# A change to a kernel

A Trainium2 kernel in raw Bass. Each change is traced through the code before it is run; then its result is given, and at the end why.

## The inputs

From the reference program:

~~~python
kernel_name = 'mk_metaformer_d2_conv_nhwc256_r2_0e1d6f'
~~~

The reference program's inputs, by name, type and shape:

~~~text
x: float32 [4, 32, 32, 128]
L0_conv_v_w: float32 [128, 256]
L0_conv_v_b: float32 [256]
L0_conv_qd_w: float32 [128, 144]
L0_conv_qd_b: float32 [144]
L0_conv_qs_w: float32 [128, 72]
L0_conv_qw_w: float32 [128, 72]
L0_conv_qw_b: float32 [72]
L0_conv_out_w: float32 [256, 128]
L0_conv_out_b: float32 [128]
L0_conv_prior: float32 [1, 1, 1, 1, 9, 2]
L0_conv_dscale: float32 [1, 1, 1, 8, 1, 1]
L0_ffn_gate_w: float32 [128, 8]
L0_ffn_gate_b: float32 [8]
L0_ffn_w1: float32 [8, 128, 512]
L0_ffn_b1: float32 [8, 512]
L0_ffn_w2: float32 [8, 512, 128]
L0_ffn_b2: float32 [8, 128]
L1_conv_Wqkv: float32 [128, 384]
L1_conv_bqkv: float32 [384]
L1_conv_rpb: float32 [8, 13, 13]
L1_conv_Wproj: float32 [128, 128]
L1_conv_bproj: float32 [128]
L1_ffn_gate_w: float32 [128, 8]
L1_ffn_gate_b: float32 [8]
L1_ffn_w1: float32 [8, 128, 512]
L1_ffn_b1: float32 [8, 512]
L1_ffn_w2: float32 [8, 512, 128]
L1_ffn_b2: float32 [8, 128]
~~~

## The kernel

This version passes the check below. Parts that the changes do not touch are left out, as marked.

~~~python
from contextlib import ExitStack
import numpy as np
import concourse.bass as bass
from concourse import mybir
ALU = mybir.AluOpType
ACT = mybir.ActivationFunctionType
AX = mybir.AxisListType
F32 = mybir.dt.float32
I32 = mybir.dt.int32
U32 = mybir.dt.uint32
P = 128
B, H, W, D = 4, 32, 32, 128
TILE_ROWS = P // W
TB = H // TILE_ROWS
NT = B * TB
G, C, K = 8, 32, 9
GK = G * K
CORNERS = 4
DG = G - 1
NQ = DG
QJ = K
PATCH = CORNERS * C
PADM = W + 1
PATCHES = H * W + PADM
MAX_SCALE = 6.0
CORNER_AT = [0, 1, W, W + 1]
VW, OFFW = G * C, GK * 4
E, F = 8, 512
FC = F // P
CAPACITY = -(-5 * B * H * W // (4 * E))
BIGGEST = float(np.finfo(np.float32).max)
NH, HD, WIN = 8, 16, 7
BLK = 4
NB = W // BLK
KW = BLK + WIN - 1
KK = KW * KW
HALO = WIN // 2
PH = H + 2 * HALO
RING = 1
QRING = 4
LEAD = TB + 1
PLEAD = 2
SRING = 4
MADE = 3
PLACES = ("norm", "turn", "offsets", "places", "corners")
class Steps:
    def __init__(self, sem, names):
        self.sem, self.names, self.at = sem, names.split(), 0
    def begin(self, eng, begun=0):
        eng.sem_inc(self.sem, (2 + begun) * len(self.names))
    def step(self, name):
        assert self.names[self.at] == name, (self.names[self.at], name)
        self.at = (self.at + 1) % len(self.names)
        return self.sem, 1
    def done(self, name, turn):
        return self.sem, turn * len(self.names) + (2 * len(self.names) + self.names.index(name) + 1)
    def all(self, turn):
        return self.done(self.names[-1], turn)
class Landed:
    def __init__(self, sem, dmas=1, ahead=1):
        self.sem, self.dmas, self.ahead = sem, dmas, ahead
    def begin(self, eng, begun=0):
        eng.sem_inc(self.sem, 16 * self.dmas * (self.ahead + begun))
    def one(self):
        return self.sem, 16
    def through(self, turn):
        return self.sem, turn * (16 * self.dmas) + (1 + self.ahead) * 16 * self.dmas
def build(nc, x, v_w, v_b, qd_w, qd_b, qs_w, qw_w, qw_b, out_w, out_b, prior, dscale,
# ... lines 69 to 71 left out
    with ctx:
        def sb(name, shape, dt=F32):
            return ctx.enter_context(nc.sbuf_tensor(name, shape, dt))
        def sem(name):
            return ctx.enter_context(nc.semaphore(name))
        def bank(name):
            return ctx.enter_context(nc.psum_tensor(name, [P, 512], F32))
        patches = nc.dram_tensor("patches", (B * G * PATCHES, PATCH), F32, kind="Internal").ap()
        vpad = nc.dram_tensor("vpad", (B * PH, PH, D), F32, kind="Internal").ap()
        X = sb("X", [P, NT, D])
# ... lines 82 to 87 left out
        heads = sb("heads", [P, NH])
        dec = sb("dec", [P, E])
        wv = sb("wv", [D, VW])
        wo = sb("wo", [D, OFFW])
        vb = sb("vb", [P, VW])
        ob = sb("ob", [P, OFFW])
        pr = sb("pr", [P, K * 2])
        ow = sb("ow", [P, 2, D])
        rows = sb("rows", [1, 2, D])
        w1 = [sb(f"w1_{n}", [D, E, F]) for n in range(2)]
        w2 = [sb(f"w2_{n}", [P, E * FC, D]) for n in range(2)]
        b1 = [sb(f"b1_{n}", [P, E * FC]) for n in range(2)]
        b2 = [sb(f"b2_{n}", [E, D]) for n in range(2)]
        gw = [sb(f"gw_{n}", [D, E]) for n in range(2)]
        gb = [sb(f"gb_{n}", [P, E]) for n in range(2)]
        taken = [sb(f"taken_{n}", [P, E]) for n in range(2)]
        wqkv = sb("wqkv", [D, 3 * D])
        bq = sb("bq", [P, 2])
        bv = sb("bv", [P, D])
        wp = sb("wp", [P, NH, D])
        bias = sb("bias", [P, 3, 3, KK])
        rank = sb("rank", [P, SRING, GK], U32)
        wq = sb("wq", [P, SRING, GK * CORNERS])
        spot = sb("spot", [P, SRING, 3, K])
        st_p, mv_p = sb("st_p", [P, NT, 6]), sb("mv_p", [P, NT, 2])
        rs_p = sb("rs_p", [P, NT])
        got = sb("got", [P, NQ, QJ * PATCH])
        ranks = sb("ranks", [P, NQ, QJ], U32)
        tent = sb("tent", [P, 2, K, W])
        made = sb("made", [P, MADE, H * W])
        v_dense = sb("v_dense", [P, NT, C])
        summed = sb("summed", [P, VW])
        summed_T = sb("summed_T", [P, 2, P])
        st_m, mv_m, sd_m, rs_m = sb("st_m", [P, 6]), sb("mv_m", [P, 2]), sb("sd_m", [P, 2]), sb("rs_m", [P, 1])
        st_q, mv_q, sd_q, rs_q = sb("st_q", [P, 6]), sb("mv_q", [P, 2]), sb("sd_q", [P, 2]), sb("rs_q", [P, 1])
        xn_q, xt_q = sb("xn_q", [P, D]), sb("xt_q", [D, P])
        xn_m = [sb(f"xn_m{n}", [P, D]) for n in range(2)]
        xt_m = [sb(f"xt_m{n}", [D, P]) for n in range(2)]
        route_b = [sb(f"route{n}", [P, 7, E]) for n in range(2)]
        small = [sb(f"small{n}", [P, 6]) for n in range(2)]
        gate_T = [sb(f"gate_T{n}", [E, P]) for n in range(2)]
        share = [sb(f"share{n}", [P, D]) for n in range(2)]
        hid = sb("hid", [P, 2, FC, P])
        acc = sb("acc", [P, D])
        fin = sb("fin", [P, 3, D])
        QT = sb("QT", [P, QRING, NB, BLK * BLK])
        KT = sb("KT", [P, RING * PH, PH])
        vt = sb("vt", [P, D])
        soft = sb("soft", [P, 4, NB])
        turns = sb("turns", [P, 1024])
        qbd = turns[:, :].rearrange("p (j h q) -> p j h q", j=NB, h=NH)
        spread = turns[:, :].rearrange("p (c q) -> p c q", c=TB)
        PT = sb("PT", [P, NB, P])[:, :, :]
        OT = sb("OT", [P, NH, P])[:, :, :]
        OT_of = OT.rearrange("p h (a k w) -> p (h a) k w", a=BLK, k=2)
        vwin = sb("vwin", [P, NB, D])[:, :, :]
        prob = sb("prob", [P, NB, KK])[:, :, :]
        arena = sb("arena", [P, 4 * D + VW + OFFW + 17 * GK])
        cut = [0]
        def part(n):
            cut[0] += n
            return arena[:, cut[0] - n:cut[0]]
        xn_p, xt_p = part(D), part(P)
        xn_o, xt_o = part(D), part(P)
        vsb, osb = part(VW), part(OFFW)
        sg = part(GK)
        pp, fl, fr, fr0, tmp = (part(2 * GK) for _ in range(5))
        wlin = part(4 * GK)
        wyw = part(2 * GK)
        pint = wyw.bitcast(I32)
        first_xn = got[:, 3, :].rearrange("p (t d) -> p t d", t=LEAD)
        first_xt = got[:, 4, :].rearrange("p (t d) -> p t d", t=LEAD)
        first_vs = got[:, 1:3, :].rearrange("p q f -> p (q f)").rearrange("p (t f) -> p t f", f=VW)
        zeros = got[:, 0, 0:PATCHES]
        Z = [bank("Z0"), bank("Z1")]
        Y = [bank("Y0"), bank("Y1")]
        M = bank("M")
        N = [bank("N0"), bank("N1")]
        CV = bank("CV")
        RB = [CV, M]
        ALL = [*Z, *Y, M, *N, CV]
        x_in = [sem(f"x_in{part}") for part in range(2)]
        first_in = sem("first_in")
        place_in = sem("place_in")
        first_out = sem("first_out")
        const_in = sem("const_in")
        rpb_in = sem("rpb_in")
        edges_out = sem("edges_out")
        zeros_out = sem("zeros_out")
        zeros_set = sem("zeros_set")
        values_out = Landed(sem("values_out"), CORNERS)
        v_out = Landed(sem("v_out"), TILE_ROWS)
        v_in = Landed(sem("v_in"), KW)
        y_out = Landed(sem("y_out"))
        got_q = [Landed(sem(f"got_{q}"), QJ, ahead=0) for q in range(NQ)]
        setup = sem("setup")
        val_v = Steps(sem("val_v"), "xn vals dense")
        val_s = Steps(sem("val_s"), "xT")
        val_t = Steps(sem("val_t"), "xT vals")
        place_v = Steps(sem("place_v"), "xn offs e1 sig off pos clamp spot spotw int flt "
                        "above floor frac frac0 in0 in1 w0 w1 wy wq flc lin rank")
        place_s = Steps(sem("place_s"), "xT exp")
        place_t = Steps(sem("place_t"), "xT offs")
        dense_v = Steps(sem("dense_v"), "apart weigh m0 m1 m2 m3 m4 m5 m6 m7 m8")
        dense_s = Steps(sem("dense_s"), "abs tent s0 s1 out")
        dense_t = Steps(sem("dense_t"), "k0 k1 k2 k3 k4 k5 k6 k7 k8 look")
        ts = range(LEAD)
        first_v = Steps(sem("first_v"), " ".join([f"xn{t}" for t in ts] + [f"vals{t} dense{t}" for t in ts]))
        first_s = Steps(sem("first_s"), " ".join(f"xT{t}" for t in ts))
        first_t = Steps(sem("first_t"), " ".join([f"xT{t}" for t in ts] + [f"vals{t}" for t in ts]))
        measured = sem("measured")
        gath_g = Steps(sem("gath_g"), "c0 c1")
        conv_v = Steps(sem("conv_v"), " ".join(f"m{q} r{q}" for q in range(NQ)) + " add")
        conv_t = Steps(sem("conv_t"), "T proj")
        conv_s = Steps(sem("conv_s"), "T")
        route_v = [Steps(sem(f"route{n}_v"), "stats aggr eps rstd xn lg max neg eqd first hot rsum pos taken "
                         "kept gate") for n in range(2)]
        route_s = [Steps(sem(f"route{n}_s"), "std xT exp gT b2") for n in range(2)]
        route_t = [Steps(sem(f"route{n}_t"), "xT lg cum gT b2") for n in range(2)]
        exp_v = Steps(sem("exp_v"), "a0 a1 a2 a3 a4 a5 a6 a7 fin clip fpart hi sign x1 x2")
        exp_s = Steps(sem("exp_s"), "h0 h1 h2 h3 h4 h5 h6 h7")
        exp_t = Steps(sem("exp_t"), "z0 z1 y0 z2 y1 z3 y2 z4 y3 z5 y4 z6 y5 z7 y6 y7")
        qkv_v = Steps(sem("qkv_v"), "stats aggr eps rstd xn q k v")
        qkv_s = Steps(sem("qkv_s"), "std xT")
        qkv_t = Steps(sem("qkv_t"), "xT qkv")
        att_v = Steps(sem("att_v"), "qbd s0 s1 max neg rsum norm o1 add")
        att_s = Steps(sem("att_s"), "exp p0 p1 o0")
        att_t = Steps(sem("att_t"), "s0 s1 p0 p1 o proj")
        passed = sem("passed")
        block = ctx.enter_context(nc.Block())
        def slots(eng, conv, route, experts, close, qkv, attend, values, places, dense):
            def slot(i, u1, u0, u0_before, ends, qk, att, e1, val=True, place=True, final=False):
                last = NT - 1
                placed = place if not isinstance(i, int) else 0 < i <= NT - PLEAD
                tents = not final
                def beside_second(e):
                    if e == 0:
                        if qk:
                            close(u0_before, 0, i - 2)
                        if e1:
                            route("gate", 1, i - 4)
                        if ends:
                            conv("turn", i - 1, i - 1 + PLEAD if placed else last)
                    if e == 1:
                        if ends:
                            conv("project", i - 1)
                            route("stats", 0, i - 1)
                        if e1:
                            route("gate_T", 1, i - 4)
                        dense("make", i, range(0, 2))
                    if e == 2:
                        if qk:
                            qkv("stats", i - 2, u0_before)
                        if ends:
                            route("norm", 0, i - 1)
                        if e1:
                            route("share", 1, i - 4)
                        dense("sum", i, range(0, 2), i - 4 if att else None)
                        dense("make", i, range(2, 4))
                    if e == 3:
# ... lines 248 to 286 left out
                def beside_first(e):
                    if e == 0:
# ... lines 289 to 292 left out
                        if val:
                            values("turn", i + LEAD, i - 1 if ends else None)
                        conv(2, i)
                    if e == 1:
# ... lines 297 to 301 left out
                    if e == 2:
                        if att:
                            attend("weights", i - 3)
                        if place:
                            places("turn", i + PLEAD, (i + LEAD if val else last, i - 1))
                        conv(4, i)
                    if e == 3:
# ... lines 309 to 343 left out
                if e1:
                    experts(u1, 1, i - 4, beside_second)
                else:
                    for e in range(E):
                        beside_second(e)
                if ends:
                    experts(u0, 0, i - 1, beside_first)
                else:
                    for e in range(E):
                        beside_first(e)
# ... lines 354 to 453 left out
            def beside_4(e):
                if e == 0:
                    close(u + 3, 1, last - 1)
                    route("gate", 1, last)
                if e == 1:
                    route("gate_T", 1, last)
                if e == 2:
                    route("share", 1, last)
# ... lines 462 to 467 left out
        CONSTS = PLACE_CONSTS = 0
        @block.sync
        def _(sp):
# ... lines 471 to 489 left out
            PLACE_CONSTS = 16 * len(place_loads)
# ... lines 491 to 525 left out
            CONSTS = 16 * len(loads)
# ... lines 527 to 542 left out
            def store_values(t):
                sp.wait_ge(*val_v.done("vals", t))
                b, m0 = t // TB, (t % TB) * P
                for q, at in enumerate(CORNER_AT):
                    dst = pv[bass.ds(b * G, G), bass.ds(m0 + (PADM - at), P), q * C:(q + 1) * C]
                    sp.dma_start(dst.rearrange("g m c -> m g c"),
                                 vsb.rearrange("p (g c) -> p g c", g=G)).then_inc(*values_out.one())
            def store_v(t):
                sp.wait_ge(*qkv_v.done("v", t))
                r = (t // TB) * PH + (t % TB) * TILE_ROWS + HALO
                for a in range(TILE_ROWS):
                    sp.dma_start(vpad[bass.ds(r + a, 1), HALO:HALO + W, :].rearrange("o w d -> (o w) d"),
                                 vt[a * W:(a + 1) * W, :]).then_inc(*v_out.one())
            windows = bass.AP(tensor=vpad.tensor, offset=0, ap=[
                [PH * D, B * PH], [D, KW], [BLK * D, NB], [1, D]])
            def load_window(t, stored):
                sp.wait_ge(*v_out.through(stored))
                sp.wait_ge(*att_t.done("o", t - 1))
                r = (t // TB) * PH + (t % TB) * TILE_ROWS
                for a in range(KW):
                    sp.dma_start(vwin[a * KW:(a + 1) * KW, :, :],
                                 windows[bass.ds(r + a, 1), :, :, :].rearrange("o c j d -> (o c) j d"))\
                        .then_inc(*v_in.one())
            yv = out.rearrange("b h w d -> (b h w) d")
            def store_out(t, u):
                sp.wait_ge(*exp_v.all(u))
                sp.dma_start(yv[bass.ds(t * P, P), :], X[:, bass.ds(t, 1), :].rearrange("p o d -> p (o d)"))\
                    .then_inc(*y_out.one())
            def slot(i, u1, qk, att, e1, val=True):
                if qk:
                    store_v(i - 2)
                if att:
                    load_window(i - 3, i - 2 if not isinstance(i, int) or i - 2 < NT else NT - 1)
                if e1:
                    store_out(i - 4, u1)
                if val:
                    store_values(i + LEAD)
# ... lines 580 to 627 left out
        def _(v):
            for s in (val_v, val_s, val_t):
                s.begin(v, begun=LEAD)
            for s in (first_v, place_v, dense_v, conv_v, *route_v, exp_v, qkv_v, att_v):
                s.begin(v)
            def values(part, t, before=None):
# ... lines 634 to 639 left out
                if part == "values":
                    v.wait_ge(*val_t.done("vals", t))
                    v.wait_ge(*values_out.through(t - 1))
                    v.tensor_tensor(vsb, CV[:, P:P + VW],
                                    vb[:, :], ALU.add).then_inc(*s("vals"))
                    v.tensor_tensor(v_dense[:, bass.ds(t, 1), :].rearrange("p o f -> p (o f)"),
                                    CV[:, P + DG * C:P + VW], vb[:, DG * C:VW], ALU.add).then_inc(*s("dense"))
            def places(part, t, before=None):
                d, s = place_v.done, place_v.step
# ... lines 649 to 653 left out
                if part == "offsets":
                    v.wait_ge(*place_t.done("offs", t))
                    v.tensor_tensor(osb, CV[:, 0:OFFW], ob[:, :], ALU.add).then_inc(*s("offs"))
                if part == "places":
                    v.wait_ge(*place_s.done("exp", t))
# ... lines 659 to 723 left out
            def dense(part, t, ks=(), before=None):
# ... lines 725 to 737 left out
                if part == "make":
                    for k in ks:
                        v.wait_ge(*(dense_t.done(f"k{k - MADE}", t) if k >= MADE else
                                    dense_t.done(f"k{k - MADE + K}", t - 1)))
                        if k == 0:
# ... lines 743 to 766 left out
            for t in range(LEAD):
                v.wait_ge(*first_t.done(f"vals{t}", 0))
                bank = ALL[t % len(ALL)]
                v.tensor_tensor(first_vs[:, t, :], bank[:, 0:VW], vb[:, :], ALU.add)\
                    .then_inc(*first_v.step(f"vals{t}"))
                v.tensor_tensor(v_dense[:, t, :], bank[:, DG * C:VW], vb[:, DG * C:VW], ALU.add)\
                    .then_inc(*first_v.step(f"dense{t}"))
            v.wait_ge(place_in, PLACE_CONSTS)
# ... lines 775 to 800 left out
            def conv(part, t, placed=None):
                d, s = conv_v.done, conv_v.step
                if isinstance(part, int):
                    q = part
                    if q == 0:
                        v.wait_ge(*place_v.done("wq", t))
                        v.wait_ge(*conv_t.done("T", t - 1))
                    g3 = got[:, q, :].rearrange("p (j c) -> p j c", c=C)
                    wj = wq[:, bass.ds(t % SRING, 1), q * QJ * CORNERS:(q + 1) * QJ * CORNERS]\
                        .rearrange("p o f -> p (o f)")
                    v.wait_ge(*got_q[q].through(t))
                    v.tensor_tensor(g3, g3, wj.unsqueeze(2).to_broadcast([P, QJ * CORNERS, C]), ALU.mult)\
                        .then_inc(*s(f"m{q}"))
                    v.wait_ge(*d(f"m{q}", t))
                    v.tensor_reduce(summed[:, q * C:(q + 1) * C],
                                    got[:, q, :].rearrange("p (j c) -> p c j", c=C), AX.X, ALU.add)\
                        .then_inc(*s(f"r{q}"))
                if part == "project":
                    xt = X[:, bass.ds(t, 1), :].rearrange("p o d -> p (o d)")
                    v.wait_ge(*conv_t.done("proj", t))
                    v.tensor_tensor(xt, CV[:, 256:384], xt, ALU.add).then_inc(*s("add"))
            def route(part, n, t, freed=None, after=None):
                d, s = route_v[n].done, route_v[n].step
                xt = X[:, bass.ds(t, 1), :].rearrange("p o d -> p (o d)")
                lg, eqd, hot, ps, kept, gate = (route_b[n][:, k, :] for k in range(6))
                if part == "stats":
                    v.wait_ge(*(conv_v, att_v)[n].all(t))
                    v.sem_inc(passed, 1)
                    v.bn_stats(st_m[:, :], xt).then_inc(*s("stats"))
                    v.wait_ge(*d("stats", t))
                    v.sem_inc(passed, 1)
                    v.bn_aggr(mv_m[:, :], st_m[:, :]).then_inc(*s("aggr"))
                    v.wait_ge(*d("aggr", t))
                    v.tensor_scalar(sd_m[:, 0:1], mv_m[:, 1:2], 1e-5, None, ALU.add).then_inc(*s("eps"))
                if part == "norm":
                    v.wait_ge(*route_s[n].done("std", t))
                    v.reciprocal(rs_m[:, :], sd_m[:, 1:2]).then_inc(*s("rstd"))
                    v.wait_ge(*d("rstd", t))
                    v.tensor_scalar(xn_m[n][:, :], xt, mv_m[:, 0:1], rs_m[:, 0:1], ALU.subtract, ALU.mult)\
                        .then_inc(*s("xn"))
                if part == "logits":
                    v.wait_ge(*route_t[n].done("lg", t))
                    v.tensor_tensor(lg, RB[n][:, 128:136], gb[n][:, :], ALU.add).then_inc(*s("lg"))
                    v.wait_ge(*d("lg", t))
                    v.tensor_reduce(small[n][:, 0:1], lg, AX.X, ALU.max).then_inc(*s("max"))
                    v.wait_ge(*d("max", t))
                    v.tensor_scalar(small[n][:, 1:2], small[n][:, 0:1], -1.0, None, ALU.mult).then_inc(*s("neg"))
                    v.scalar_tensor_tensor(out=eqd, in0=lg, scalar=small[n][:, 0:1], in1=dec[:, :],
                                           op0=ALU.is_equal, op1=ALU.mult).then_inc(*s("eqd"))
                    v.wait_ge(*d("eqd", t))
                    v.tensor_reduce(small[n][:, 2:3], eqd, AX.X, ALU.max).then_inc(*s("first"))
                    v.wait_ge(*d("first", t))
                    v.tensor_scalar(hot, eqd, small[n][:, 2:3], None, ALU.is_equal).then_inc(*s("hot"))
                if part == "gate":
                    v.wait_ge(*route_s[n].done("exp", t))
                    v.reciprocal(small[n][:, 4:5], small[n][:, 3:4]).then_inc(*s("rsum"))
                    v.wait_ge(*route_t[n].done("cum", t))
                    v.tensor_tensor(ps, RB[n][:, 136:144], taken[n][:, :], ALU.add).then_inc(*s("pos"))
                    v.wait_ge(*d("pos", t))
                    v.tensor_tensor(taken[n][:, :], RB[n][:, 144:152], taken[n][:, :], ALU.add)\
                        .then_inc(*s("taken"))
                    v.scalar_tensor_tensor(out=kept, in0=ps, scalar=float(CAPACITY), in1=hot,
                                           op0=ALU.is_le, op1=ALU.mult).then_inc(*s("kept"))
                    v.wait_ge(*d("kept", t))
                    v.tensor_scalar(gate, kept, small[n][:, 4:5], None, ALU.mult).then_inc(*s("gate"))
            def add_up(u, n, t, e0, e1):
                d, s = exp_v.done, exp_v.step
                gate = route_b[n][:, 5, :]
                v.wait_ge(*exp_t.done(f"y{e1 - 1}", u))
                for e in range(e0, e1):
                    so_far = acc
                    if e == 0:
                        v.wait_ge(*route_v[n].done("gate", t))
                        v.wait_ge(*route_s[n].done("b2", t))
                        v.wait_ge(*exp_v.all(u - 1))
                        so_far = share[n]
                    else:
                        v.wait_ge(*d(f"a{e - 1}", u))
                    v.scalar_tensor_tensor(out=acc[:, :], in0=Y[e // 4][:, (e % 4) * D:(e % 4 + 1) * D],
                                           scalar=gate[:, e:e + 1], in1=so_far[:, :],
                                           op0=ALU.mult, op1=ALU.add).then_inc(*s(f"a{e}"))
            def experts(u, n, t, beside):
                for e in range(E):
                    beside(e)
                    if e == 4:
                        add_up(u, n, t, 0, 4)
            def close(u, n, t):
                d, s = exp_v.done, exp_v.step
                xt = X[:, bass.ds(t, 1), :].rearrange("p o d -> p (o d)")
                add_up(u, n, t, 4, E)
                finite, clip, hi = (fin[:, k, :] for k in range(3))
                v.wait_ge(*d(f"a{E - 1}", u))
                v.tensor_scalar(finite, acc[:, :], 0.0, 0.0, ALU.mult, ALU.is_equal).then_inc(*s("fin"))
                v.tensor_scalar(clip, acc[:, :], -BIGGEST, BIGGEST, ALU.max, ALU.min).then_inc(*s("clip"))
                v.wait_ge(*d("clip", u))
                v.tensor_tensor(clip, clip, finite, ALU.mult).then_inc(*s("fpart"))
                v.tensor_scalar(hi, acc[:, :], BIGGEST, None, ALU.is_gt).then_inc(*s("hi"))
                v.wait_ge(*d("hi", u))
                v.scalar_tensor_tensor(out=hi, in0=acc[:, :], scalar=-BIGGEST, in1=hi,
                                       op0=ALU.is_lt, op1=ALU.subtract).then_inc(*s("sign"))
                v.tensor_tensor(xt, xt, clip, ALU.add).then_inc(*s("x1"))
                v.wait_ge(*d("x1", u))
                v.scalar_tensor_tensor(out=xt, in0=hi, scalar=-1e4, in1=xt,
                                       op0=ALU.mult, op1=ALU.add).then_inc(*s("x2"))
            def qkv(part, t, u=None, before=None):
                d, s = qkv_v.done, qkv_v.step
                xt = X[:, bass.ds(t, 1), :].rearrange("p o d -> p (o d)")
                if part == "stats":
                    v.wait_ge(*exp_v.all(u))
                    v.sem_inc(passed, 1)
                    v.bn_stats(st_q[:, :], xt).then_inc(*s("stats"))
                    v.wait_ge(*d("stats", t))
                    v.sem_inc(passed, 1)
                    v.bn_aggr(mv_q[:, :], st_q[:, :]).then_inc(*s("aggr"))
                    v.wait_ge(*d("aggr", t))
                    v.tensor_scalar(sd_q[:, 0:1], mv_q[:, 1:2], 1e-6, None, ALU.add).then_inc(*s("eps"))
                if part == "norm":
                    v.wait_ge(*qkv_s.done("std", t))
                    v.reciprocal(rs_q[:, :], sd_q[:, 1:2]).then_inc(*s("rstd"))
                    v.wait_ge(*d("rstd", t))
                    v.tensor_scalar(xn_q[:, :], xt, mv_q[:, 0:1], rs_q[:, 0:1], ALU.subtract, ALU.mult)\
                        .then_inc(*s("xn"))
                if part == "project":
                    r = t % QRING
                    v.wait_ge(*qkv_t.done("qkv", t))
                    v.tensor_scalar(QT[:, bass.ds(r, 1), :, :].rearrange("p o j (a c) -> p (o a) j c", a=BLK),
                                    M[:, 128:256].rearrange("p (a j c) -> p a j c", a=BLK, j=NB),
                                    bq[:, 0:1], HD ** -0.5, ALU.add, ALU.mult).then_inc(*s("q"))
                    kr = (t // TB) % RING * PH + (t % TB) * TILE_ROWS + HALO
                    v.tensor_scalar(KT[:, bass.ds(kr, TILE_ROWS), HALO:HALO + W],
                                    M[:, 256:384].rearrange("p (a w) -> p a w", a=TILE_ROWS),
                                    bq[:, 1:2], None, ALU.add).then_inc(*s("k"))
                    v.wait_ge(*v_out.through(t - 1))
                    v.tensor_tensor(vt[:, :], M[:, 384:512], bv[:, :], ALU.add).then_inc(*s("v"))
            def attend(part, t, after=None, looked=None):
                d, s = att_v.done, att_v.step
                if part == "queries":
                    v.wait_ge(*att_t.done("s1", t - 1))
                    v.wait_ge(*dense_t.done("look", looked))
                    v.tensor_tensor(qbd, QT[:, bass.ds(t % QRING, 1), :, :].rearrange("p o j q -> p (o j) q")
                                    .unsqueeze(2).to_broadcast([P, NB, NH, BLK * BLK]),
                                    heads[:, :].unsqueeze(1).unsqueeze(3).to_broadcast([P, NB, NH, BLK * BLK]),
                                    ALU.mult).then_inc(*s("qbd"))
                if part == "scores":
                    row = (t % TB + (TB - 1)) // TB + (t % TB + 1) // TB
                    bt = bias[:, bass.ds(row, 1), :, :].rearrange("p o j k -> p (o j) k")
                    for k, blocks in enumerate((((0, 1, 0), (1, 4, 1)), ((4, 7, 1), (7, 8, 2)))):
                        v.wait_ge(*att_t.done(f"s{k}", t))
                        for j0, j1, kind in blocks:
                            a, b = (j0 % 4) * P, (j0 % 4 + j1 - j0) * P
                            ins = v.tensor_tensor(
                                prob[:, j0:j1, :],
                                N[k][:, a:b].rearrange("p (j k) -> p j k", k=P)[:, :, 0:KK],
                                bt[:, kind:kind + 1, :].to_broadcast([P, j1 - j0, KK]), ALU.add)
                        ins.then_inc(*s(f"s{k}"))
                    v.wait_ge(*d("s1", t))
                    v.tensor_reduce(soft[:, 0, :], prob, AX.X, ALU.max).then_inc(*s("max"))
                    v.wait_ge(*d("max", t))
                    v.tensor_scalar(soft[:, 1, :], soft[:, 0, :], -1.0, None, ALU.mult).then_inc(*s("neg"))
                if part == "weights":
                    v.wait_ge(*att_s.done("exp", t))
                    v.reciprocal(soft[:, 3, :], soft[:, 2, :]).then_inc(*s("rsum"))
# ... lines 963 to 971 left out
                    v.tensor_tensor(xt, N[0][:, 0:D], xt, ALU.add).then_inc(*s("add"))
            slots(v, conv, route, experts, close, qkv, attend, values, places, dense)
        @block.scalar
        def _(a):
            for s in (first_s, place_s, dense_s, conv_s, *route_s, exp_s, qkv_s, att_s):
                s.begin(a)
            def values(part, t, before=None):
                if part == "turn":
                    a.wait_ge(*val_t.done("xT", t))
                    a.activation(xt_p, CV[:, 0:P], ACT.Copy).then_inc(*val_s.step("xT"))
            def places(part, t, before=None):
                s = place_s.step
                if part == "turn":
                    a.wait_ge(*place_t.done("xT", t))
                    a.activation(xt_o, CV[:, 384:512], ACT.Copy).then_inc(*s("xT"))
                if part == "offsets":
                    a.wait_ge(*place_v.done("offs", t))
                    a.activation(sg, osb[:, 2 * GK:3 * GK], ACT.Exp, scale=-1.0).then_inc(*s("exp"))
# ... lines 990 to 1007 left out
            def measure(t0, t1, first):
                a.wait_ge(measured, first + 2 * (t1 - t0) + 1)
                a.activation(rs_p[:, t0:t1], rs_p[:, t0:t1], ACT.Sqrt).then_inc(measured, 1)
            measure(0, LEAD, 0)
            for t in range(LEAD):
                a.wait_ge(*first_t.done(f"xT{t}", 0))
                a.activation(first_xt[:, t, :], ALL[t % len(ALL)][:, 384:512], ACT.Copy)\
                    .then_inc(*first_s.step(f"xT{t}"))
            for part in PLACES:
# ... lines 1017 to 1021 left out
            def conv(part, t, placed=None):
                if part == "turn":
                    a.wait_ge(*conv_t.done("T", t))
                    a.activation(summed_T[:, :, :].rearrange("p n q -> p (n q)"), CV[:, 0:256], ACT.Copy)\
                        .then_inc(*conv_s.step("T"))
            def route(part, n, t, freed=None, after=None):
# ... lines 1028 to 1042 left out
                if part == "share":
                    a.wait_ge(*route_t[n].done("b2", t))
                    a.activation(share[n][:, :], RB[n][:, 280:408], ACT.Copy).then_inc(*s("b2"))
            def experts(u, n, t, beside):
                def relu(e):
                    a.wait_ge(*exp_t.done(f"z{e}", u))
                    a.wait_ge(*(exp_t.done(f"y{e - 2}", u) if e >= 2 else exp_t.done(f"y{e + 6}", u - 1)))
                    for c in range(FC):
                        ins = a.activation(hid[:, e % 2, c, :], Z[e % 2][:, c * P:(c + 1) * P], ACT.Relu,
                                           bias=b1[n][:, e * FC + c:e * FC + c + 1])
                    ins.then_inc(*exp_s.step(f"h{e}"))
                relu(0)
                for e in range(E):
                    if e + 1 < E:
                        relu(e + 1)
                    beside(e)
            def close(u, n, t):
                pass
            def qkv(part, t, u=None, before=None):
                s = qkv_s.step
                if part == "stats":
                    a.wait_ge(*qkv_v.done("eps", t))
                    a.activation(sd_q[:, 1:2], sd_q[:, 0:1], ACT.Sqrt).then_inc(*s("std"))
                if part == "turn":
                    a.wait_ge(*qkv_t.done("xT", t))
                    a.activation(xt_q[:, :], M[:, 0:P], ACT.Copy).then_inc(*s("xT"))
            def attend(part, t, after=None, looked=None):
                s = att_s.step
                if part == "scores":
                    a.wait_ge(*att_v.done("neg", t))
                    for j in range(NB):
                        ins = a.activation(prob[:, j, :], prob[:, j, :], ACT.Exp, bias=soft[:, 1, j:j + 1],
                                           accum_out=soft[:, 2, j:j + 1])
                    ins.then_inc(*s("exp"))
                if part == "turn":
                    for k in range(2):
# ... lines 1079 to 1087 left out
        def _(pe):
            for s in (first_t, place_t, dense_t, conv_t, *route_t, exp_t, qkv_t, att_t):
                s.begin(pe)
            def values(part, t, before=None):
                s = val_t.step
                if part == "turn":
                    pe.wait_ge(*val_v.done("xn", t))
                    pe.wait_ge(*val_v.done("dense", t - 1))
                    if before is not None:
                        pe.wait_ge(*route_s[0].done("b2", before))
                    pe.transpose(CV[:, 0:P], xn_p, ident[:, :]).then_inc(*s("xT"))
                if part == "values":
                    pe.wait_ge(*val_s.done("xT", t))
                    pe.matmul(CV[:, P:P + VW], xt_p, wv[:, :], start=True, stop=True).then_inc(*s("vals"))
            def places(part, t, before=None):
                s = place_t.step
                if part == "turn":
                    pe.wait_ge(*place_v.done("xn", t))
                    pe.wait_ge(*val_v.done("dense", before[0]))
                    pe.wait_ge(*place_v.done("offs", t - 1))
                    pe.wait_ge(*route_s[0].done("b2", before[1]))
                    pe.transpose(CV[:, 384:512], xn_o, ident[:, :]).then_inc(*s("xT"))
                if part == "offsets":
                    pe.wait_ge(*place_s.done("xT", t))
                    pe.matmul(CV[:, 0:OFFW], xt_o, wo[:, :], start=True, stop=True).then_inc(*s("offs"))
            def dense(part, t, ks=(), before=None):
                s = dense_t.step
                if part == "sum":
                    for k in ks:
# ... lines 1117 to 1121 left out
                        for c in range(TB):
                            ins = pe.matmul(N[c // 4][:, (c % 4) * P:(c % 4 + 1) * P],
                                            made[:, k % MADE, c * P:(c + 1) * P], ident[:, :],
                                            start=(k == 0 and c % 4 == 0), stop=(k == K - 1 and c % 4 == 3))
                        ins.then_inc(*s(f"k{k}"))
                if part == "look":
                    pe.wait_ge(*dense_s.done("s1", t))
                    for c in range(TB):
                        ins = pe.matmul(N[0][:, 0:C], spread[:, c, :],
                                        v_dense[:, bass.ds(t // TB * TB + c, 1), :].rearrange("p o c -> p (o c)"),
                                        start=(c == 0), stop=(c == TB - 1))
                    ins.then_inc(*s("look"))
            pe.wait_ge(first_in, 16 * 3)
            for t in range(LEAD):
                pe.wait_ge(*first_v.done(f"xn{t}", 0))
                if t >= len(ALL):
                    pe.wait_ge(*first_s.done(f"xT{t - len(ALL)}", 0))
                pe.transpose(ALL[t % len(ALL)][:, 384:512], first_xn[:, t, :], ident[:, :])\
                    .then_inc(*first_t.step(f"xT{t}"))
            for t in range(LEAD):
                pe.wait_ge(*first_s.done(f"xT{t + len(ALL) if t + len(ALL) < LEAD else t}", 0))
                if t >= len(ALL):
                    pe.wait_ge(*first_v.done(f"dense{t - len(ALL)}", 0))
                pe.matmul(ALL[t % len(ALL)][:, 0:VW], first_xt[:, t, :], wv[:, :], start=True, stop=True)\
                    .then_inc(*first_t.step(f"vals{t}"))
            pe.wait_ge(place_in, PLACE_CONSTS)
            pe.wait_ge(*first_v.all(0))
            for t in range(PLEAD):
                for part in PLACES:
                    places(part, t, (LEAD - 1, -1))
            pe.wait_ge(setup, 7 + NH)
            def conv(part, t, placed=None):
                s = conv_t.step
                if part == "turn":
                    pe.wait_ge(*conv_v.done(f"r{NQ - 1}", t))
                    pe.wait_ge(*dense_s.done("out", t))
                    pe.wait_ge(*route_s[0].done("b2", t - 1))
                    pe.wait_ge(*place_v.done("offs", placed))
                    for n in range(2):
                        ins = pe.transpose(CV[:, n * P:(n + 1) * P], summed[:, n * P:(n + 1) * P], ident[:, :])
                    ins.then_inc(*s("T"))
                if part == "project":
                    pe.wait_ge(*conv_s.done("T", t))
                    pe.matmul(CV[:, 256:384], ones[0:1, :], rows[:, 0, :], start=True, stop=False)
                    pe.matmul(CV[:, 256:384], summed_T[:, 0, :], ow[:, 0, :], start=False, stop=False)
                    pe.matmul(CV[:, 256:384], summed_T[:, 1, :], ow[:, 1, :], start=False, stop=True)\
                        .then_inc(*s("proj"))
            def route(part, n, t, freed=None, after=None):
                s = route_t[n].step
                if part == "turn":
                    pe.wait_ge(*route_v[n].done("xn", t))
                    if n == 1:
                        pe.wait_ge(*route_s[n].done("b2", t - 1))
                        pe.wait_ge(*qkv_v.done("v", after))
                    pe.transpose(RB[n][:, 0:P], xn_m[n][:, :], ident[:, :]).then_inc(*s("xT"))
                if part == "logits":
                    pe.wait_ge(*route_s[n].done("xT", t))
                    pe.matmul(RB[n][:, 128:136], xt_m[n][:, :], gw[n][:, :], start=True, stop=True)\
                        .then_inc(*s("lg"))
                if part == "gate":
                    pe.wait_ge(*route_v[n].done("hot", t))
                    hot = route_b[n][:, 2, :]
                    pe.matmul(RB[n][:, 136:144], tri[:, :], hot, start=True, stop=True)
                    pe.matmul(RB[n][:, 144:152], ones[:, :], hot, start=True, stop=True).then_inc(*s("cum"))
                if part == "gate_T":
                    pe.wait_ge(*route_v[n].done("gate", t))
                    pe.matmul(RB[n][0:E, 152:280], route_b[n][:, 5, :], ident[:, :], start=True, stop=True)\
                        .then_inc(*s("gT"))
                if part == "share":
                    pe.wait_ge(*route_s[n].done("gT", t))
                    pe.matmul(RB[n][:, 280:408], gate_T[n][:, :], b2[n][:, :], start=True, stop=True)\
                        .then_inc(*s("b2"))
            def experts(u, n, t, beside):
                s = exp_t.step
                def up(e):
                    pe.wait_ge(*(exp_s.done(f"h{e - 2}", u) if e >= 2 else exp_s.done(f"h{e + 6}", u - 1)))
                    if e == 0:
                        pe.wait_ge(*route_s[n].done("xT", t))
                    for c in range(FC):
                        ins = pe.matmul(Z[e % 2][:, c * P:(c + 1) * P], w1[n][:, e, c * P:(c + 1) * P],
                                        xt_m[n][:, :], start=True, stop=True)
                    ins.then_inc(*s(f"z{e}"))
                def down(e):
                    pe.wait_ge(*exp_s.done(f"h{e}", u))
                    if e % 4 == 0:
                        pe.wait_ge(*exp_v.done(f"a{e + 3}", u - 1))
                    for c in range(FC):
                        ins = pe.matmul(Y[e // 4][:, (e % 4) * D:(e % 4 + 1) * D], hid[:, e % 2, c, :],
                                        w2[n][:, e * FC + c, :], start=(c == 0), stop=(c == FC - 1))
                    ins.then_inc(*s(f"y{e}"))
                up(0)
                for e in range(E):
                    if e + 1 < E:
                        up(e + 1)
                    down(e)
                    beside(e)
            def close(u, n, t):
                pass
            def qkv(part, t, u=None, before=None):
                s = qkv_t.step
                if part == "turn":
                    pe.wait_ge(*qkv_v.done("xn", t))
                    pe.wait_ge(*route_s[1].done("b2", t - 2 if before is None else before))
                    pe.transpose(M[:, 0:P], xn_q[:, :], ident[:, :]).then_inc(*s("xT"))
                if part == "project":
                    pe.wait_ge(*qkv_s.done("xT", t))
                    for n in range(2):
                        pe.matmul(M[:, (n + 1) * P:(n + 2) * P], wqkv[:, n * D:(n + 1) * D], xt_q[:, :],
                                  start=True, stop=True)
                    pe.matmul(M[:, 384:512], xt_q[:, :], wqkv[:, 2 * D:3 * D], start=True, stop=True)\
                        .then_inc(*s("qkv"))
            def attend(part, t, after=None, looked=None):
                s = att_t.step
                if part == "queries":
                    kr = (t // TB) % RING * PH + (t % TB) * TILE_ROWS
                    pe.wait_ge(*att_v.done("qbd", t))
                    pe.wait_ge(*qkv_v.done("k", after))
                    pe.wait_ge(*att_v.done("add", t - 1))
                    pe.wait_ge(*dense_s.done("out", looked))
                    for j in range(NB):
                        ins = pe.matmul(N[j // 4][:, (j % 4) * P:(j % 4) * P + KK],
                                        qbd[:, j, :, :].rearrange("p h q -> p (h q)"),
                                        KT[:, bass.ds(kr, KW), j * BLK:j * BLK + KW], start=True, stop=True)
                        if j % 4 == 3:
                            ins.then_inc(*s(f"s{j // 4}"))
                if part == "turn":
                    pe.wait_ge(*att_v.done("norm", t))
                    for j in range(NB):
                        ins = pe.transpose(N[j // 4][0:KK, (j % 4) * P:(j % 4 + 1) * P], prob[:, j, :],
                                           ident[:, :])
                        if j % 4 == 3:
                            ins.then_inc(*s(f"p{j // 4}"))
                if part == "values":
                    pe.wait_ge(*att_s.done("p1", t))
                    pe.wait_ge(*v_in.through(t))
                    for j in range(NB):
                        o = N[j // 4][:, :].rearrange("p (h a w) -> p h a w", h=NH, a=BLK)
                        ins = pe.matmul(o[:, :, :, (j % 4) * BLK:(j % 4 + 1) * BLK], vwin[0:KK, j, :],
                                        PT[0:KK, j, :], start=True, stop=True)
                    ins.then_inc(*s("o"))
                if part == "project":
                    pe.wait_ge(*att_v.done("o1", t))
                    pe.wait_ge(*att_s.done("o0", t))
                    pe.matmul(N[0][:, 0:D], ones[0:1, :], rows[:, 1, :], start=True, stop=False)
                    for h in range(NH):
                        ins = pe.matmul(N[0][:, 0:D], OT[:, h, :], wp[:, h, :], start=False, stop=(h == NH - 1))
                    ins.then_inc(*s("proj"))
            slots(pe, conv, route, experts, close, qkv, attend, values, places, dense)
def constants():
    p = np.arange(P)
    t = np.arange(NT)
    f = np.float32
    pos = np.zeros((P, NT, 2), f)
    pos[:, :, 0] = (p % W)[:, None]
    pos[:, :, 1] = (p // W)[:, None] + (t % TB)[None, :] * TILE_ROWS
    base = np.broadcast_to(np.arange(B * G).reshape(B, G) * PATCHES + PADM, (P, B, G)).astype(f)
    q = p % (BLK * BLK)
    a = np.arange(KW)
    ok = []
    for at, blocks in ((q // BLK, (0, 1, TB - 1)), (q % BLK, (0, 1, NB - 1))):
        first = np.array([4 * k for k in blocks])
        key = first[None, :, None] - HALO + a[None, None, :]
        start = np.clip(first[None, :] + at[:, None] - HALO, 0, H - WIN)
# ... lines 1285 to 1293 left out
CONV = ["v_w", "v_b", "qd_w", "qd_b", "qs_w", "qw_w", "qw_b", "out_w", "out_b", "prior", "dscale"]
MOE = ["gate_w", "gate_b", "w1", "b1", "w2", "b2"]
ATT = ["Wqkv", "bqkv", "rpb", "Wproj", "bproj"]
def program(nc, aps, out):
    build(nc, aps["x"], *[aps[f"L0_conv_{n}"] for n in CONV],
          [[aps[f"L{k}_ffn_{n}"] for n in MOE] for k in range(2)],
          *[aps[f"L1_conv_{n}"] for n in ATT],
          *[aps[n] for n in ("c_ident", "c_tri", "c_iota", "c_pos", "c_base", "c_heads", "c_dec", "c_mask")], out)
def kernel(**inputs):
# ... lines 1303 to 1306 left out
    for name, a in {**{k: np.asarray(v) for k, v in inputs.items()}, **constants()}.items():
        a = np.ascontiguousarray(a)
        arrays[f"in_{name}"] = a
        aps[name] = nc.dram_tensor(f"in_{name}", a.shape, mybir.dt.from_np(a.dtype), kind="ExternalInput").ap()
    out = nc.dram_tensor("out_0", (B, H, W, D), F32, kind="ExternalOutput").ap()
# ... lines 1312 to 1315 left out
~~~

## The check

Each version is built for the chip and then run in the instruction-level simulator with its race detector on. The run must end, and the outputs must be finite and agree with the reference within bounds. A version can fail by a data race, a semaphore race, a deadlock, NaN or inf, wrong values, a read of memory that it has not written, or a refusal by the build. The simulator fills memory that was never written with NaN and refuses most reads of bytes that still belong to an earlier tile.

## Change 1, to the kernel above

~~~diff
--- before.py
+++ after.py
@@ -160,12 +160,12 @@
         first_vs = got[:, 1:3, :].rearrange("p q f -> p (q f)").rearrange("p (t f) -> p t f", f=VW)
         zeros = got[:, 0, 0:PATCHES]
         Z = [bank("Z0"), bank("Z1")]
-        Y = [bank("Y0"), bank("Y1")]
+        Y = bank("Y")
         M = bank("M")
         N = [bank("N0"), bank("N1")]
         CV = bank("CV")
         RB = [CV, M]
-        ALL = [*Z, *Y, M, *N, CV]
+        ALL = [*Z, Y, M, *N, CV]
         x_in = [sem(f"x_in{part}") for part in range(2)]
         first_in = sem("first_in")
         place_in = sem("place_in")
@@ -876,14 +876,14 @@
                         so_far = share[n]
                     else:
                         v.wait_ge(*d(f"a{e - 1}", u))
-                    v.scalar_tensor_tensor(out=acc[:, :], in0=Y[e // 4][:, (e % 4) * D:(e % 4 + 1) * D],
+                    v.scalar_tensor_tensor(out=acc[:, :], in0=Y[:, (e % 4) * D:(e % 4 + 1) * D],
                                            scalar=gate[:, e:e + 1], in1=so_far[:, :],
                                            op0=ALU.mult, op1=ALU.add).then_inc(*s(f"a{e}"))
             def experts(u, n, t, beside):
                 for e in range(E):
-                    beside(e)
                     if e == 4:
                         add_up(u, n, t, 0, 4)
+                    beside(e)
             def close(u, n, t):
                 d, s = exp_v.done, exp_v.step
                 xt = X[:, bass.ds(t, 1), :].rearrange("p o d -> p (o d)")
@@ -1204,9 +1204,9 @@
                 def down(e):
                     pe.wait_ge(*exp_s.done(f"h{e}", u))
                     if e % 4 == 0:
-                        pe.wait_ge(*exp_v.done(f"a{e + 3}", u - 1))
+                        pe.wait_ge(*(exp_v.done("a3", u) if e == 4 else exp_v.done("a7", u - 1)))
                     for c in range(FC):
-                        ins = pe.matmul(Y[e // 4][:, (e % 4) * D:(e % 4 + 1) * D], hid[:, e % 2, c, :],
+                        ins = pe.matmul(Y[:, (e % 4) * D:(e % 4 + 1) * D], hid[:, e % 2, c, :],
                                         w2[n][:, e * FC + c, :], start=(c == 0), stop=(c == FC - 1))
                     ins.then_inc(*s(f"y{e}"))
                 up(0)
~~~

### Trace

1. Hunks in order.
- `Y` changes from a list of two PSUM tensors (Y0, Y1) to one tensor. `ALL` shrinks from 8 banks to 7: Z0, Z1, Y, M, N0, N1, CV.
- `add_up` reads `Y[:, (e % 4) * D:...]`.
- Vector's `experts` runs `add_up(u, n, t, 0, 4)` before `beside(4)`.
- PE's `down` waits for `a3` of u at e=4 and `a7` of u-1 at e=0, and writes `Y[:, ...]`.

2. Shapes. `Y` is [128, 512] fp32, one 2 KiB bank. e%4 gives columns 0, 128, 256 and 384, ending at 512. `Y[:, a:b]` on a tensor is a legal PE output and a legal Vector PSUM input. Seven banks fit in eight. No printed line still indexes `Y[e // 4]`.

3. Do experts 4-7 overwrite 0-3 before they are read? PE e=4 waits `exp_v.done("a3", u)`. `add_up` steps a0..a3 carry their increments on the reading instructions, each waiting for the previous. All four reads are complete before the y4 matmuls. Closed by that wait.

4. Do experts 0-3 of u overwrite 4-7 of u-1? Down(0) waits `a7` of u-1, which follows the reads a4..a7 in `close`. Down(1..3) and down(5..7) come later in the same PE queue. For u=0: the target is -15 + 30 + 7 + 1 = 23, and `begin` gives 30, so it passes at once.

5. Can Vector read the bank while PE writes another column of it? The Trainium skill's PSUM page makes any same-bank, same-quadrant access by two engines a collision, even at other columns. `add_up(0,4)` waits y3, and the next Y write waits a3. `add_up(4,8)` waits y7, and the next write waits a7. The two phases never overlap.

6. Accumulation flags: `start=(c == 0)` clears the bank's bits, but each four-matmul group finishes before the next begins. Finished columns keep their data. No group is left open.

7. Deadlock at e=4? PE runs up(4), down(3), beside(3), up(5), down(4), beside(4). Vector runs beside(3), add_up, beside(4). `add_up` needs y3, already issued, a7 of u-1, the gate, and scalar `b2`. Were Vector's beside(4) still first, it could await PE's beside(4), stuck behind a3; the moved call avoids that. Scalar's relu(5) needs z5 and y3, both before down(4).

8. Is `b2` issued before e=4? For n=1, `route("share", 1, i - 4)` is at e=2. For n=0 its line is left out, but PE's `values("turn", ..., i - 1)` in beside_first(0) and `places("turn", ...)` in beside_first(2) already wait for `b2` of i-1. In the printed order it has to be issued by then.

9. Deadlock at down(0), now needing a7 of u-1? In beside_second(0), `close(u0_before, 0, i - 2)` is the first Vector call, needing only y7 of the earlier turn. In the tail `beside_4`, close is also first. In beside_first(0) the lines before `values` are left out, so the close for `u1` is not visible. The printed siblings put it first; nothing shown contradicts this. When e1 is false, Vector still runs beside_second(0) without waiting for a new down(0).

10. Prologue, LEAD = 9 and 7 banks. Transposes: t=0..6 use banks 0..6; t=7 waits xT0 and reuses Z0; t=8 waits xT1 and reuses Z1. Value matmuls: t=0 waits xT7, t=1 waits xT8, and t=2..8 wait for counts already met. This also clears all scalar reads. t=7 waits dense0 and t=8 waits dense1, so Vector has read Z0 and Z1. Vector and scalar use the same `t % len(ALL)`.

11. CV is now bank 6, used by t=6 rather than t=7. `pe.wait_ge(*first_v.all(0))` waits dense8 before `places` writes CV. Later PE uses of Z, Y, M and N follow it too.

12. Removed order: the old down(4) wait on a7 of u-1 is covered by down(0). The old down(0) wait on a3 is implied by a7. `acc` is still protected by `exp_v.all(u - 1)`. The names in `exp_v` and `exp_t` keep their order. Beside(4)'s own waits served no operand of `add_up`, which waits for each itself.

13. No fault is found. The riskiest access is PE's y4 write into the bank Vector has just read, closed by the `a3` wait. The remaining risk is the unseen position of one `close`. The forecast is that the version passes.

Verdict before the run: it passes the check (chance of passing: 90 in 100).

### Result

The version passed the check. It also gave the right result on a Trainium2 chip.

## Why change 1 passed

A near version failed with a data race:

~~~text
PsumBankConflict: PSUM bank conflict (core 0): PE WRITE(Y) and the earlier DVE READ(Y) both use PSUM bank 2, partitions 0-31, and nothing orders them: the earlier instruction is DVE instruction #257 and engine PE is only synchronized with DVE instructions through #256.
[cut]
~~~

From that version to this one:

~~~diff
--- before.py
+++ after.py
@@ -1204,5 +1204,6 @@
                 def down(e):
                     pe.wait_ge(*exp_s.done(f"h{e}", u))
-                    pe.wait_ge(*(exp_v.done(f"a{e - 4}", u) if e >= 4 else exp_v.done(f"a{e + 4}", u - 1)))
+                    if e % 4 == 0:
+                        pe.wait_ge(*(exp_v.done("a3", u) if e == 4 else exp_v.done("a7", u - 1)))
                     for c in range(FC):
                         ins = pe.matmul(Y[:, (e % 4) * D:(e % 4 + 1) * D], hid[:, e % 2, c, :],
~~~

Experts 4-7 now write the bank that still holds experts 0-3, so it could most easily have broken where PE starts a half while Vector is still reading the other half. The line `pe.wait_ge(*(exp_v.done("a3", u) if e == 4 else exp_v.done("a7", u - 1)))` prevents it. PE enters each half only after the last of Vector's four chained reads, and Vector reads only after `y3` or `y7`.

The near version waited per column, on `a{e - 4}` or `a{e + 4}`. That protects the overwritten columns but not the bank. With `a0` met, PE may write columns 0-127 while the `a1` read takes columns 128-255. The message says this: PE is synchronized through #256, the read is #257, both in bank 2. The pair is likely `y4` against `a1`; `y0` against `a5` has the same form, and the message does not name the step.

The rule comes from the message and from the Trainium skill's PSUM page: guard by bank and quadrant, not by address.

Waiting at `y4` for a sum of the same turn, `a0` in the near version and `a3` here, also makes the Vector order matter. Calling `add_up` before `beside(4)` lets `a3` be reached without anything PE issues after `down(4)`. The old order with this wait is not run.

The trace in hindsight. The forecast was right. Step 5 decided it: the two phases never share the bank, because each next write waits for `a3` or `a7`.

Step 7 has one false item: it says `add_up` needs "a7 of u-1". The code waits `exp_v.all(u - 1)`, which is `x2`, the last of 15 steps. Vector issues it earlier in `close`, so the conclusion stands.

The recounts hold: 23 against 30 in step 4, and 9 prologue tiles over 7 banks in step 10.

Step 9 rested partly on left-out lines, the place of the `close` for `u1` in `beside_first`; step 8 partly on inference about the unseen n=0 `share`. The pass settles both for the deadlock question.

To carry over. When two PSUM tensors are folded into one bank, check that the writer waits for the last read of the whole bank, not only of the columns it overwrites. Then check that the reader can reach that read without work the writer issues only after its wait.
